# A change to a kernel

A Trainium2 kernel in raw Bass. Each change is traced through the code before it is run; then its result is given, and at the end why.

## The inputs

The reference program's inputs, by name, type and shape:

~~~text
x: float32 [8, 256, 128]
condB_deltat: float32 [8]
itok_B_0_15: int32 [8]
L0_cond_amplitudes: float32 [64]
L0_cond_frequencies: float32 [64]
L0_attn_ln_w: float32 [2, 128]
L0_attn_ln_b: float32 [2, 128]
L0_attn_Wk: float32 [2, 128, 128]
L0_attn_Wv: float32 [2, 128, 128]
L0_attn_Wr: float32 [2, 128, 128]
L0_attn_Wo: float32 [2, 128, 128]
L0_cond2_weight: float32 [16, 128, 128]
L0_cond2_bias: float32 [16, 128]
L0_ffn_wg: float32 [128, 8]
L0_ffn_w1: float32 [8, 128, 512]
L0_ffn_b1: float32 [8, 512]
L0_ffn_w2: float32 [8, 512, 128]
L0_ffn_b2: float32 [8, 128]
~~~

## The kernel

This version passes the check below. Parts that the changes do not touch are left out, as marked.

~~~python
from contextlib import ExitStack
import concourse.bass as bass
from concourse import mybir
ALU = mybir.AluOpType
ACT = mybir.ActivationFunctionType
AX_X = mybir.AxisListType.X
F32 = mybir.dt.float32
BF16 = mybir.dt.bfloat16
I32 = mybir.dt.int32
B, S, D = 8, 256, 128
J = 4
Q = 4
BT = B * S // Q
NL = 2
E, DFF = 8, 512
FC = DFF // D
NCAT = 16
NTOK = B * S
CAP = int(1.25 * NTOK / E)
SLOTS = E * CAP
PAIRS = E // 2
PC = 2 * CAP // 128
CHUNKS = [range(CAP // 128), range(CAP // 128, PC)]
REM = 128 - CAP % 128
LAST_ORDER = [0, 1, 3, 2, 4]
ROW = 2 * D + 2
GATE, TOK = 2 * D, 2 * D + 1
NOBODY = 1 << 20
DECAY = 0.95
EPS = 1e-5
WARM = 57
HALF = 2
NSTEP = Q * NL
TURNS = Q + 9
P_LNW, P_LNB, P_B1, P_B2, P_BIAS = 0, NL, 2 * NL, 2 * NL + E * FC, 2 * NL + E * FC + E
NPAR = P_BIAS + NCAT
R_DT, R_AMP, R_FREQ = 0, Q, Q + 1
NROT = Q + 2
TWO_PI = 6.283185307179586
C1 = 6.28125
C2 = TWO_PI - C1
PI_IN = 3.1415925
ROUND = 12582912.0
def build(nc, x, rot_par, itok, params, wqkv, w_cat, wg, w1, w2, b2_last, out):
    ctx = ExitStack()
    with ctx:
        def sb(name, shape, dt=F32):
            return ctx.enter_context(nc.sbuf_tensor(name, shape, dt))
        def sem(name):
            return ctx.enter_context(nc.semaphore(name))
        slots = nc.dram_tensor("slots", (SLOTS + NTOK, ROW), F32).ap()
# ... lines 52 to 56 left out
        wcat = sb("wcat", [128, B, D])
# ... lines 58 to 61 left out
        identf = sb("identf", [128, 128])
        before = sb("before", [128, 128], BF16)
# ... lines 64 to 80 left out
        cat_sel = sb("cat_sel", [128, B, NCAT])
        bias = sb("bias", [128, B])
        ang = sb("ang", [128, Q])
        turns = sb("turns", [128, 2, Q])
# ... lines 85 to 89 left out
        asn = sb("asn", [128, Q])
        sx = sb("sx", [128, Q, BT])
        h = sb("h", [128, Q, J, D])
        xh = sb("xh", [128, Q, J, D])
        stats = sb("stats", [128, NSTEP, J, 6])
        mv = sb("mv", [128, NSTEP, J, 2])
        veps = sb("veps", [128, NSTEP, J])
        rstd = sb("rstd", [128, NSTEP, J])
        nmean = sb("nmean", [128, NSTEP, J - HALF])
        shift = sb("shift", [128, NSTEP, J - HALF])
        nrm = sb("nrm", [128, 2, J, D])
        xn = sb("xn", [128, 2, BT])
        vs = sb("vs", [128, 2, BT])
        th = sb("th", [128, 2, BT])
        kv = sb("kv", [128, 2, BT])
        st = sb("st", [128, 2, BT])
        y = sb("y", [128, 2, BT])
        x1t = sb("x1t", [128, 2, BT])
        yt = sb("yt", [128, 2, BT])
        rows = sb("rows", [128, Q, J, ROW])
        lmax = sb("lmax", [128, Q, J])
        ldif = sb("ldif", [128, Q, J, E])
# ... lines 112 to 118 left out
        pos = sb("pos", [128, Q, J])
        ofs = sb("ofs", [128, Q, J])
        kept = sb("kept", [128, Q, J])
        slot = sb("slot", [128, Q, J], I32)
        got = sb("got", [128, PAIRS, PC, ROW])
        gt = sb("gt", [128, 2, 2 * CAP])
        hid = sb("hid", [128, 2, FC, CAP])
        ot = sb("ot", [128, 2, 2 * CAP])
        res_b2 = sb("res_b2", [128, 2, D])
        fin = sb("fin", [128, PAIRS, PC, D])
        bank = [ctx.enter_context(nc.psum_tensor(f"bank{i}", [128, 512], F32)) for i in range(8)]
        psT, psK, psV, psR, psO, psX, psY, psS = bank
        logits = psS[:, 0:J * E].rearrange("p (j e) -> p j e", j=J)
        before_ps = psV[:, 0:J * E].rearrange("p (j e) -> p j e", j=J)
        x_in = [sem(f"x_in{q}") for q in range(Q)]
        rot_in, tok_in, par_in, wg_in = sem("rot_in"), sem("tok_in"), sem("par_in"), sem("wg_in")
        wt_in = [sem(f"wt_in{l}") for l in range(NL)]
        wcat_in = [sem(f"wcat_in{b}") for b in range(B)]
        w1_in = [sem(f"w1_in{i}") for i in range(PAIRS)]
        w2_in = [sem(f"w2_in{i}") for i in range(PAIRS)]
        slots_empty = sem("slots_empty")
        zeroed, ident_ok, tri_ok, consts_ok, iotas_ok = (sem("zeroed"), sem("ident_ok"), sem("tri_ok"),
                                                         sem("consts_ok"), sem("iotas_ok"))
        empty_ok, tables_ok, wrow_ok, bias_ok, cat_step = (sem("empty_ok"), sem("tables_ok"), sem("wrow_ok"),
                                                           sem("bias_ok"), sem("cat_step"))
        ang_step, angles_ok, sin_ok, cos_step, amp_ok, rot_ok = (sem("ang_step"), sem("angles_ok"), sem("sin_ok"),
                                                                 sem("cos_step"), sem("amp_ok"), sem("rot_ok"))
        sx_ok, h_ok = sem("sx_ok"), sem("h_ok")
        nmean_ok, shift_ok, nrm_a, nrm_v = sem("nmean_ok"), sem("shift_ok"), sem("nrm_a"), sem("nrm_v")
        stat_step, mv_ok, veps_ok, rstd_ok, tp_ok, xn_ok = (
            sem("stat_step"), sem("mv_ok"), sem("veps_ok"), sem("rstd_ok"), sem("tp_ok"), sem("xn_ok"))
        v_mm, r_mm, k_mm, vs_ok, th_ok, kv_ok, st_ok, y_ok, wo_ok, res_ok, xh_ok = (
            sem("v_mm"), sem("r_mm"), sem("k_mm"), sem("vs_ok"), sem("th_ok"), sem("kv_ok"), sem("st_ok"),
            sem("y_ok"), sem("wo_ok"), sem("res_ok"), sem("xh_ok"))
        x1_tp, x1t_ok, lin_ok, yt_ok, yrow_tp, yrow_ok, logit_ok = (
            sem("x1_tp"), sem("x1t_ok"), sem("lin_ok"), sem("yt_ok"), sem("yrow_tp"), sem("yrow_ok"), sem("logit_ok"))
        lmax_ok, ldif_ok, lexp_ok, lsum_ok, gate_ok, key_ok, kmax_ok, hot_ok = (
            sem("lmax_ok"), sem("ldif_ok"), sem("lexp_ok"), sem("lsum_ok"), sem("gate_ok"), sem("key_ok"),
            sem("kmax_ok"), sem("hot_ok"))
        base_ok, before_ok, sel_ok, pos_ok, ofs_ok, kept_ok, slot_ok = (
            sem("base_ok"), sem("before_ok"), sem("sel_ok"),
            sem("pos_ok"), sem("ofs_ok"), sem("kept_ok"), sem("slot_ok"))
        scattered, out_first = sem("scattered"), sem("out_first")
# ... lines 162 to 170 left out
        def hid_parts(e):
            return [FC * e + fc for fc in range(FC)]
        block = ctx.enter_context(nc.Block())
        @block.sync
        def _(sp):
# ... lines 176 to 193 left out
            for q in range(Q):
                sp.wait_ge(res_ok, Q + q + 1)
                sp.dma_start(out_q[q], rows[:, q, :, D:2 * D]).then_inc(out_first, 16)
            sp.wait_ge(scattered, 16 * Q * J)
            for i in range(PAIRS):
# ... lines 199 to 201 left out
        def _(pool):
# ... lines 203 to 209 left out
            pool.iota(trashi[:, :, :], pattern=[[BT, Q], [1, J]], base=SLOTS, channel_multiplier=J
                      ).then_inc(iotas_ok, 1)
            pool.memset(identf[:, :], 0.0).then_inc(zeroed, 1)
            pool.wait_ge(zeroed, 1)
            pool.affine_select(out=identf[:, :], in_=identf[:, :], compare_op=ALU.not_equal, fill=1.0, base=0,
# ... lines 215 to 218 left out
            def power(n):
                pool.wait_ge(mv_ok, J * (n + 1))
                pool.tensor_scalar(veps[:, n, :], mv[:, n, :, 1], EPS, None, ALU.add).then_inc(veps_ok, 1)
                pool.tensor_scalar(nmean[:, n, :], mv[:, n, HALF:J, 0], -1.0, None, ALU.mult).then_inc(nmean_ok, 1)
                pool.wait_ge(veps_ok, n + 1)
                if n == 0:
                    pool.wait_ge(consts_ok, 1)
                pool.tensor_tensor(rstd[:, n, :], veps[:, n, :], mhalf[:, :], ALU.pow).then_inc(rstd_ok, 1)
                pool.wait_ge(rstd_ok, n + 1)
                pool.wait_ge(nmean_ok, n + 1)
                pool.tensor_tensor(shift[:, n, :], nmean[:, n, :], rstd[:, n, HALF:J], ALU.mult).then_inc(shift_ok, 1)
            def gather_maps(b):
                pool.indirect_dma_start(wcat[:, b, :], None, w_cat,
                                        bass.IndirectOffsetOnAxis(ap=wrow[:, b:b + 1], axis=0)
                                        ).then_inc(wcat_in[b], 16)
            def add_x(q):
                pool.wait_ge(res_ok, q + 1)
                pool.tensor_tensor(xh[:, q, :, :], h[:, q, :, :],
                                   xt[:, q, :].rearrange("p (j d) -> p j d", j=J), ALU.add).then_inc(xh_ok, 1)
# ... lines 238 to 243 left out
            pool.memset(before[:, :], 1.0).then_inc(zeroed, 1)
            pool.tensor_copy(identb[:, :], identf[:, :]).then_inc(consts_ok, 1)
            pool.memset(onesb[:, :], 1.0).then_inc(consts_ok, 1)
            pool.memset(warm[:, :], 1.0).then_inc(consts_ok, 1)
# ... lines 248 to 252 left out
            pool.wait_ge(wrow_ok, 1)
            for n in range(Q, NSTEP):
                power(n)
                add_x(n - Q)
                gather_maps(2 * (n - Q))
                gather_maps(2 * (n - Q) + 1)
            def scatter(q):
                pool.wait_ge(slot_ok, q + 1)
                pool.wait_ge(gate_ok, q + 1)
                pool.wait_ge(yrow_ok, q + 1)
                if q == 0:
                    pool.wait_ge(slots_empty, 16 * PAIRS)
                    pool.wait_ge(iotas_ok, 4 + Q)
                for j in range(J):
                    pool.indirect_dma_start(slots, bass.IndirectOffsetOnAxis(ap=slot[:, q, j:j + 1], axis=0),
                                            rows[:, q, j, :], None).then_inc(scattered, 16)
            for q in range(Q):
                scatter(q)
            pool.wait_ge(out_first, 16 * Q)
            for i in range(PAIRS):
                for n, c in enumerate(LAST_ORDER if i == PAIRS - 1 else range(PC)):
                    pool.wait_ge(fin_ok, PC * i + n + 1)
                    pool.indirect_dma_start(
# ... lines 276 to 279 left out
        def _(act):
# ... lines 281 to 284 left out
            for q in range(Q):
                act.wait_ge(x_in[q], 16)
                act.activation(sx[:, q, :], xt[:, q, :], ACT.Copy, scale=asn[:, q:q + 1]).then_inc(sx_ok, 1)
            act.preload_act_table(ACT.Exp)
            def normalize(n):
                act.wait_ge(shift_ok, n + 1)
                act.wait_ge(rstd_ok, n + 1)
                if n < Q:
                    act.wait_ge(h_ok, n + 1)
                else:
                    act.wait_ge(res_ok, n - Q + 1)
                if n >= 2:
                    act.wait_ge(tp_ok, n - 1)
                for j in range(HALF, J):
                    last = act.activation(nrm[:, n % 2, j, :], h[:, n % Q, j, :], ACT.Identity,
                                          bias=shift[:, n, j - HALF:j - HALF + 1], scale=rstd[:, n, j:j + 1])
                last.then_inc(nrm_a, 1)
            def evac_xn(n):
                l = n // Q
                act.wait_ge(tp_ok, n + 1)
                if n == 0:
                    act.wait_ge(par_in, 16)
                if n >= 2:
                    act.wait_ge(k_mm, n - 1)
                act.activation(xn[:, n % 2, :].rearrange("d (p j) -> d j p", j=J),
                               psT[:, :].rearrange("d (j p) -> d j p", j=J), ACT.Identity,
                               bias=par[:, P_LNB + l:P_LNB + l + 1], scale=par[:, P_LNW + l:P_LNW + l + 1]
                               ).then_inc(xn_ok, 1)
            def evac_vr(n):
                act.wait_ge(v_mm, n + 1)
                if n >= 2:
                    act.wait_ge(kv_ok, n - 1)
                act.activation(vs[:, n % 2, :], psV[:, :], ACT.Copy, scale=0.5 * (1.0 - DECAY)).then_inc(vs_ok, 1)
                act.wait_ge(r_mm, n + 1)
                if n >= 2:
                    act.wait_ge(y_ok, n - 1)
                act.activation(th[:, n % 2, :], psR[:, :], ACT.Tanh, scale=0.5).then_inc(th_ok, 1)
            def post_x1t(q):
                act.wait_ge(x1_tp, q + 1)
                if q >= 2:
                    act.wait_ge(lin_ok, 2 * q - 2)
                act.activation(x1t[:, q % 2, :], psT[:, :], ACT.Copy).then_inc(x1t_ok, 1)
            def post_yt(q):
                if q == 0:
                    act.wait_ge(bias_ok, 1)
                if q >= 2:
                    act.wait_ge(logit_ok, q - 1)
                for b2 in range(2):
                    act.wait_ge(lin_ok, 2 * q + b2 + 1)
                    part = [t.rearrange("d (j b f) -> d b j f", j=J, b=2)[:, b2]
                            for t in (yt[:, q % 2, :], (psY, psO)[b2][:, :])]
                    last = act.activation(part[0], part[1], ACT.Identity, bias=bias[:, 2 * q + b2:2 * q + b2 + 1])
                last.then_inc(yt_ok, 1)
            def post_rows(q):
                act.wait_ge(yrow_tp, q + 1)
                act.activation(rows[:, q, :, 0:D], psX[:, :].rearrange("p (j d) -> p j d", j=J), ACT.Copy
                               ).then_inc(yrow_ok, 1)
            def post_exp(q):
                act.wait_ge(ldif_ok, q + 1)
                act.activation(lexp[:, q, :, :], ldif[:, q, :, :], ACT.Exp).then_inc(lexp_ok, 1)
            for t in range(TURNS):
                if 0 <= t - 8 < Q:
                    post_rows(t - 8)
                if t < NSTEP:
                    normalize(t)
                if 0 <= t - 1 < NSTEP:
                    evac_vr(t - 1)
                if 0 <= t - 7 < Q:
                    post_x1t(t - 7)
                    post_yt(t - 7)
                if 0 <= t - 8 < Q:
                    post_exp(t - 8)
                if t < NSTEP:
                    evac_xn(t)
            def gather_t(i):
                act.wait_ge(g_tp, i + 1)
                if i >= 2:
                    act.wait_ge(hid_mm, 2 * FC * (i - 1))
                act.activation(gt[:, i % 2, 0:512], bank[0][:, :], ACT.Copy).then_inc(gt_a, 1)
            def relu(e, parts=None):
                for n in parts or hid_parts(e)[0::2]:
                    act.wait_ge(hid_mm, n + 1)
                    if e >= 2:
                        act.wait_ge(out_mm, e - 1)
                    act.activation(hid[:, e % 2, n % FC, :], bank[2 + n % 3][:, 0:CAP], ACT.Relu,
                                   bias=par[:, P_B1 + n:P_B1 + n + 1]).then_inc(hid_a, 1)
            def out_t(e):
                act.wait_ge(out_mm, e + 1)
                if e >= 4:
                    act.wait_ge(o_tp, 2 * (e // 2) - 2)
                w = REM if e == E - 1 else CAP
                act.activation(ot[:, (e // 2) % 2, (e % 2) * CAP:(e % 2) * CAP + w], bank[5][:, 0:w], ACT.Identity,
                               bias=par[:, P_B2 + e:P_B2 + e + 1]).then_inc(ot_ok, 1)
            gather_t(0)
            for e in range(E - 1):
# ... lines 380 to 385 left out
            out_t(E - 2)
            relu(E - 1, [FC * (E - 1) + 2])
            out_t(E - 1)
        @block.tensor
        def _(pe):
            def transposes(n):
                pe.wait_ge(nrm_v, n + 1)
                pe.wait_ge(nrm_a, n + 1)
                if n == 0:
                    pe.wait_ge(ident_ok, 1)
                else:
                    pe.wait_ge(xn_ok, n)
                if n == NSTEP - 1:
                    pe.wait_ge(x1t_ok, 1)
                for j in range(J):
                    last = pe.transpose(psT[:, j * 128:(j + 1) * 128], nrm[:, n % 2, j, :], identf[:, :])
                last.then_inc(tp_ok, 1)
            def project_vr(n):
                l = n // Q
                if n % Q == 0:
                    pe.wait_ge(wt_in[l], 16)
                pe.wait_ge(xn_ok, n + 1)
                if n >= 1:
                    pe.wait_ge(vs_ok, n)
                pe.matmul(psV[:, :], wt[:, l, 1, :], xn[:, n % 2, :], start=True, stop=True).then_inc(v_mm, 1)
                if n >= 1:
                    pe.wait_ge(th_ok, n)
                pe.matmul(psR[:, :], wt[:, l, 2, :], xn[:, n % 2, :], start=True, stop=True).then_inc(r_mm, 1)
            def project_k(n):
                l = n // Q
                if n >= 1:
                    pe.wait_ge(kv_ok, n)
                pe.matmul(psK[:, :], wt[:, l, 0, :], xn[:, n % 2, :], start=True, stop=True).then_inc(k_mm, 1)
            def mix_out(n):
                l = n // Q
                pe.wait_ge(y_ok, n + 1)
                if n >= 1:
                    pe.wait_ge(res_ok, n)
                if n > Q:
                    pe.wait_ge(yt_ok, n - Q)
                yj = y[:, n % 2, :].rearrange("d (p j) -> d j p", j=J)
                for j in range(J):
                    last = pe.matmul(psO[:, j * 128:(j + 1) * 128], yj[:, j, :], wt[:, l, 3, :], start=True, stop=True)
                last.then_inc(wo_ok, 1)
            def post_x1(q):
                pe.wait_ge(res_ok, Q + q + 1)
                if q >= 1:
                    pe.wait_ge(xn_ok, NSTEP)
                    pe.wait_ge(x1t_ok, q)
                for j in range(J):
                    last = pe.transpose(psT[:, j * 128:(j + 1) * 128], rows[:, q, j, D:2 * D], identf[:, :])
                last.then_inc(x1_tp, 1)
            def post_linear(q):
                pe.wait_ge(x1t_ok, q + 1)
                if q >= 1:
                    pe.wait_ge(yt_ok, q)
                for b2 in range(2):
                    pe.wait_ge(wcat_in[2 * q + b2], 16)
                    part = [t.rearrange("d (j b f) -> d b j f", j=J, b=2)[:, b2]
                            for t in ((psY, psO)[b2][:, :], x1t[:, q % 2, :])]
                    pe.matmul(part[0], wcat[:, 2 * q + b2, :], part[1], start=True, stop=True).then_inc(lin_ok, 1)
            def post_gate(q):
                pe.wait_ge(yt_ok, q + 1)
                if q >= 1:
                    pe.wait_ge(yrow_ok, q)
                for j in range(J):
                    last = pe.transpose(psX[:, j * 128:(j + 1) * 128], yt[:, q % 2, j * 128:(j + 1) * 128],
                                        identf[:, :])
                last.then_inc(yrow_tp, 1)
                if q == 0:
                    pe.wait_ge(wg_in, 16)
                else:
                    pe.wait_ge(ldif_ok, q)
                for j in range(J):
                    last = pe.matmul(logits[:, j, :], yt[:, q % 2, j * 128:(j + 1) * 128], wg_sb[:, :],
                                     start=True, stop=True)
                last.then_inc(logit_ok, 1)
            def post_before(q):
                if q == 0:
                    pe.wait_ge(vs_ok, NSTEP)
                    pe.wait_ge(tri_ok, 1)
                    pe.wait_ge(consts_ok, 4)
                else:
                    pe.wait_ge(sel_ok, q)
                for n in range(q * J):
                    pe.matmul(before_ps[:, :, :], onesb[:, :],
                              hot[:, n // J, n % J, :].unsqueeze(1).to_broadcast([128, J, E]),
                              start=(n == 0), stop=False)
                pe.wait_ge(hot_ok, q + 1)
                for j in range(J):
                    last = pe.matmul(before_ps[:, :, :], before[:, :],
                                     hot[:, q, j, :].unsqueeze(1).to_broadcast([128, J, E]),
                                     start=(q == 0 and j == 0), stop=(j == J - 1))
                    if j + 1 < J:
                        pe.matmul(before_ps[:, j + 1:J, :], identb[:, :],
                                  hot[:, q, j, :].unsqueeze(1).to_broadcast([128, J - 1 - j, E]),
                                  start=False, stop=False, skip_group_check=True)
                last.then_inc(before_ok, 1)
            for t in range(TURNS):
                if 0 <= t - 9 < Q:
                    post_before(t - 9)
                if 0 <= t - 3 < NSTEP:
                    mix_out(t - 3)
                if 0 <= t - 8 < Q:
                    post_gate(t - 8)
                if 0 <= t - 1 < NSTEP:
                    project_vr(t - 1)
                if 0 <= t - 7 < Q:
                    post_x1(t - 7)
                if 0 <= t - 1 < NSTEP:
                    project_k(t - 1)
                if 0 <= t - 7 < Q:
                    post_linear(t - 7)
                if t < NSTEP:
                    transposes(t)
            def gather_t(i):
                pe.wait_ge(in_got[i], 16)
                if i >= 1:
                    pe.wait_ge(gt_a, i)
                    pe.wait_ge(gt_v, i)
                for c in range(PC):
                    last = pe.transpose(bank[c // 4][:, (c % 4) * 128:(c % 4 + 1) * 128], got[:, i, c, 0:D],
                                        identf[:, :])
                last.then_inc(g_tp, 1)
            def hidden(e, parts=None):
                i = e // 2
                if e % 2 == 0:
                    pe.wait_ge(w1_in[i], 16)
                    pe.wait_ge(gt_a, i + 1)
                    pe.wait_ge(gt_v, i + 1)
                for n in parts or hid_parts(e):
                    if n >= 3:
                        pe.wait_ge(hid_v if (n - 3) % 2 else hid_a, (n - 3) // 2 + 1)
                    pe.matmul(bank[2 + n % 3][:, 0:CAP], w1_sb[:, e, (n % FC) * 128:(n % FC + 1) * 128],
                              gt[:, i % 2, (e % 2) * CAP:(e % 2 + 1) * CAP], start=True, stop=True
                              ).then_inc(hid_mm, 1)
            def outer(e, width=CAP):
                if e % 2 == 0:
                    pe.wait_ge(w2_in[e // 2], 16)
                if e >= 1:
                    pe.wait_ge(ot_ok, e)
                for n in hid_parts(e):
                    pe.wait_ge(hid_v if n % 2 else hid_a, n // 2 + 1)
                    last = pe.matmul(bank[5][:, 0:width], w2_sb[:, e, n % FC, :], hid[:, e % 2, n % FC, 0:width],
                                     start=(n % FC == 0), stop=(n % FC == FC - 1))
                last.then_inc(out_mm, 1)
            def direct(c):
                first = c * 128 - CAP
                for n in hid_parts(E - 1):
                    pe.wait_ge(hid_v if n % 2 else hid_a, n // 2 + 1)
                    last = pe.matmul(bank[c - 3][:, 0:D], hid[:, (E - 1) % 2, n % FC, first:first + 128],
                                     w2_sb[:, E - 1, n % FC, :], start=(n % FC == 0), stop=(n % FC == FC - 1))
                last.then_inc(direct_mm, 1)
            def back(e):
                i = e // 2
                pe.wait_ge(ot_ok, e + 1)
                if i >= 1:
                    pe.wait_ge(fin_ok, PC * (i - 1) + CHUNKS[e % 2][-1] + 1)
                for n, c in enumerate(CHUNKS[e % 2][:1] if e == E - 1 else CHUNKS[e % 2]):
                    last = pe.transpose(bank[6 + e % 2][:, n * 128:(n + 1) * 128],
                                        ot[:, i % 2, c * 128:(c + 1) * 128], identf[:, :])
                last.then_inc(o_tp, 1)
            for _n in range(WARM):
                pe.matmul(psY[:, :], onesb[:, :], warm[:, :], start=True, stop=True)
            gather_t(0)
            hidden(0)
# ... lines 552 to 569 left out
        def _(dve):
            steps = {}
            def link(ins, s):
                steps[s.name] = steps.get(s.name, 0) + 1
                ins.then_inc(s, 1)
                dve.wait_ge(s, steps[s.name])
# ... lines 576 to 592 left out
            def rotate(q):
                half = BT // 2
                hq = h[:, q, :, :].rearrange("p j d -> p (j d)")
                dve.wait_ge(sx_ok, q + 1)
                dve.scalar_tensor_tensor(hq[:, 0:half], xt[:, q, 0:half], ac[:, q:q + 1], sx[:, q, half:BT],
                                         ALU.mult, ALU.subtract)
                dve.scalar_tensor_tensor(hq[:, half:BT], xt[:, q, half:BT], ac[:, q:q + 1], sx[:, q, 0:half],
                                         ALU.mult, ALU.add).then_inc(h_ok, 1)
            def norm_stats(n):
                q = n % Q
                if n < Q:
                    dve.wait_ge(h_ok, q + 1)
                else:
                    dve.wait_ge(res_ok, q + 1)
                for j in range(J):
                    dve.bn_stats(stats[:, n, j, :], h[:, q, j, :]).then_inc(stat_step, 1)
                for j in range(J):
                    dve.wait_ge(stat_step, J * n + j + 1)
                    dve.bn_aggr(mv[:, n, j, :], stats[:, n, j, :]).then_inc(mv_ok, 1)
            def normalize(n):
                dve.wait_ge(rstd_ok, n + 1)
                if n >= 2:
                    dve.wait_ge(tp_ok, n - 1)
                for j in range(HALF):
                    last = dve.tensor_scalar(nrm[:, n % 2, j, :], h[:, n % Q, j, :], mv[:, n, j, 0:1],
                                             rstd[:, n, j:j + 1], ALU.subtract, ALU.mult)
                last.then_inc(nrm_v, 1)
            def times(n):
                dve.wait_ge(k_mm, n + 1)
                dve.wait_ge(vs_ok, n + 1)
                dve.tensor_tensor(kv[:, n % 2, :], psK[:, :], vs[:, n % 2, :], ALU.mult).then_inc(kv_ok, 1)
            def scan(n):
                dve.wait_ge(kv_ok, n + 1)
                if n == 0:
                    dve.wait_ge(tables_ok, 2)
                dve.tensor_tensor_scan(st[:, n % 2, :], decay[:, :], kv[:, n % 2, :], 0.0, ALU.mult, ALU.add
                                       ).then_inc(st_ok, 1)
            def gate_y(n):
                dve.wait_ge(st_ok, n + 1)
                dve.wait_ge(th_ok, n + 1)
                if n >= 2:
                    dve.wait_ge(wo_ok, n - 1)
                dve.scalar_tensor_tensor(y[:, n % 2, :], th[:, n % 2, :], 1.0, st[:, n % 2, :], ALU.add, ALU.mult
                                         ).then_inc(y_ok, 1)
            def residual(n):
                q = n % Q
                dve.wait_ge(wo_ok, n + 1)
                ps = psO[:, :].rearrange("p (j d) -> p j d", j=J)
                if n < Q:
                    dve.wait_ge(nrm_a, n + 1)
                    dve.tensor_tensor(h[:, q, :, :], ps, h[:, q, :, :], ALU.add).then_inc(res_ok, 1)
                else:
                    dve.wait_ge(xh_ok, q + 1)
                    dve.tensor_tensor(rows[:, q, :, D:2 * D], ps, xh[:, q, :, :], ALU.add).then_inc(res_ok, 1)
            def tables():
                dve.memset(decay[:, :], DECAY).then_inc(tables_ok, 1)
                dve.wait_ge(tables_ok, 1)
                dve.memset(decay[:, :].rearrange("p (b t) -> p b t", b=2)[:, :, 0:1], 0.0).then_inc(tables_ok, 1)
            def category():
                dve.wait_ge(iotas_ok, 4)
                dve.wait_ge(tok_in, 16)
                dve.tensor_copy(rowf[:, :], rowi[:, :])
                dve.tensor_copy(catf[:, :, :], cati[:, :, :])
                dve.tensor_copy(rank[:, :, :], ranki[:, :, :])
                dve.tensor_copy(trash[:, :, :], trashi[:, :, :])
                link(dve.tensor_copy(idf[:, :], tok_id[:, :]), cat_step)
                dve.tensor_scalar(wrow[:, :], idf[:, :], float(D), rowf[:, 0:1], ALU.mult, ALU.add
                                  ).then_inc(wrow_ok, 1)
                link(dve.tensor_tensor(cat_hot[:, :, :], catf[:, :, :],
                                       idf[:, :].unsqueeze(2).to_broadcast([128, B, NCAT]), ALU.is_equal), cat_step)
                dve.wait_ge(par_in, 16)
                link(dve.tensor_tensor(cat_sel[:, :, :], cat_hot[:, :, :],
                                       par[:, P_BIAS:P_BIAS + NCAT].unsqueeze(1).to_broadcast([128, B, NCAT]),
                                       ALU.mult), cat_step)
                dve.tensor_reduce(bias[:, :], cat_sel[:, :, :], AX_X, ALU.add).then_inc(bias_ok, 1)
            def gate_max(q):
                dve.wait_ge(logit_ok, q + 1)
                dve.tensor_reduce(lmax[:, q, :], logits, AX_X, ALU.max).then_inc(lmax_ok, 1)
            def gate_dif(q):
                dve.wait_ge(lmax_ok, q + 1)
                dve.tensor_tensor(ldif[:, q, :, :], logits, lmax[:, q, :].unsqueeze(2).to_broadcast([128, J, E]),
                                  ALU.subtract).then_inc(ldif_ok, 1)
            def gate_key(q):
                dve.wait_ge(ldif_ok, q + 1)
                dve.scalar_tensor_tensor(key[:, q, :, :], ldif[:, q, :, :], 0.0, rank[:, :, :],
                                         ALU.is_ge, ALU.mult).then_inc(key_ok, 1)
            def gate_first(q):
                dve.wait_ge(key_ok, q + 1)
                dve.tensor_reduce(kmax[:, q, :], key[:, q, :, :], AX_X, ALU.max).then_inc(kmax_ok, 1)
            def gate_hot(q):
                dve.wait_ge(kmax_ok, q + 1)
                dve.tensor_tensor(hot[:, q, :, :], key[:, q, :, :],
                                  kmax[:, q, :].unsqueeze(2).to_broadcast([128, J, E]), ALU.is_equal
                                  ).then_inc(hot_ok, 1)
                dve.scalar_tensor_tensor(base[:, q, :], kmax[:, q, :], -float(CAP), trash[:, q, :],
                                         ALU.mult, ALU.subtract).then_inc(base_ok, 1)
            def gate_sum(q):
                dve.wait_ge(lexp_ok, q + 1)
                dve.tensor_reduce(lsum[:, q, :], lexp[:, q, :, :], AX_X, ALU.add).then_inc(lsum_ok, 1)
            def gate_value(q):
                dve.wait_ge(lsum_ok, q + 1)
                dve.reciprocal(rows[:, q, :, GATE], lsum[:, q, :]).then_inc(gate_ok, 1)
            def place_sel(q):
                dve.wait_ge(before_ok, q + 1)
                dve.wait_ge(hot_ok, q + 1)
                dve.tensor_tensor(sel[:, q, :, :], before_ps, hot[:, q, :, :], ALU.mult).then_inc(sel_ok, 1)
            def place_pos(q):
                dve.wait_ge(sel_ok, q + 1)
                dve.tensor_reduce(pos[:, q, :], sel[:, q, :, :], AX_X, ALU.add).then_inc(pos_ok, 1)
            def place_ofs(q):
                dve.wait_ge(pos_ok, q + 1)
                dve.wait_ge(base_ok, q + 1)
                dve.scalar_tensor_tensor(ofs[:, q, :], pos[:, q, :], float(SLOTS), base[:, q, :],
                                         ALU.add, ALU.add).then_inc(ofs_ok, 1)
            def place_kept(q):
                dve.wait_ge(ofs_ok, q + 1)
                dve.scalar_tensor_tensor(kept[:, q, :], pos[:, q, :], float(CAP), ofs[:, q, :],
                                         ALU.is_lt, ALU.mult).then_inc(kept_ok, 1)
            def place_slot(q):
                dve.wait_ge(kept_ok, q + 1)
                dve.tensor_tensor(slot[:, q, :], kept[:, q, :], trash[:, q, :], ALU.add).then_inc(slot_ok, 1)
            for t in range(TURNS):
                att, mixed, summed = t < NSTEP, 0 <= t - 2 < NSTEP, 0 <= t - 3 < NSTEP
                gated, placed = 0 <= t - 8 < Q, 0 <= t - 9 < Q
                if t < Q:
                    rotate(t)
                if att:
                    norm_stats(t)
                if t == 1:
                    tables()
                if t == 3:
                    category()
                if placed:
                    gate_sum(t - 9)
                    place_sel(t - 9)
                    gate_value(t - 9)
                    place_pos(t - 9)
                if summed:
                    residual(t - 3)
                if placed:
                    place_ofs(t - 9)
                if mixed:
                    times(t - 2)
                if gated:
                    gate_max(t - 8)
                if gated:
                    gate_dif(t - 8)
                if placed:
                    place_kept(t - 9)
                if mixed:
                    scan(t - 2)
                if placed:
                    place_slot(t - 9)
                if gated:
                    gate_key(t - 8)
                if att:
                    normalize(t)
                if gated:
                    gate_first(t - 8)
                    gate_hot(t - 8)
                if mixed:
                    gate_y(t - 2)
            def gather_t(i):
                dve.wait_ge(g_tp, i + 1)
                if i >= 2:
                    dve.wait_ge(hid_mm, 2 * FC * (i - 1))
                dve.tensor_copy(gt[:, i % 2, 512:2 * CAP], bank[1][:, 0:2 * CAP - 512]).then_inc(gt_v, 1)
            def relu(e, parts=None):
                for n in parts or hid_parts(e)[1::2]:
                    dve.wait_ge(hid_mm, n + 1)
                    if e >= 2:
                        dve.wait_ge(out_mm, e - 1)
                    dve.tensor_scalar(hid[:, e % 2, n % FC, :], bank[2 + n % 3][:, 0:CAP],
                                      par[:, P_B1 + n:P_B1 + n + 1], 0.0, ALU.add, ALU.max).then_inc(hid_v, 1)
            def finish_direct(c):
                dve.wait_ge(direct_mm, c - 2)
                dve.wait_ge(res_b2_ok, c - 2)
                dve.scalar_tensor_tensor(fin[:, PAIRS - 1, c, :], bank[c - 3][:, 0:D],
                                         got[:, PAIRS - 1, c, GATE:GATE + 1], res_b2[:, c - 3, :], ALU.mult, ALU.add
                                         ).then_inc(fin_ok, 1)
            def finish(e):
                i = e // 2
                dve.wait_ge(o_tp, e + 1)
                dve.wait_ge(rest_got[i], 16)
                for n, c in enumerate(CHUNKS[e % 2][:1] if e == E - 1 else CHUNKS[e % 2]):
                    dve.scalar_tensor_tensor(fin[:, i, c, :], bank[6 + e % 2][:, n * 128:(n + 1) * 128],
                                             got[:, i, c, GATE:GATE + 1], got[:, i, c, D:2 * D], ALU.mult, ALU.add
                                             ).then_inc(fin_ok, 1)
# ... lines 781 to 799 left out
def kernel(**inputs):
# ... lines 801 to 804 left out
    def cols(v):
        return v.reshape(-1, D).T
    laid = {
        "x": a["x"].reshape(Q * 128, BT),
        "rot_par": np.concatenate([
            np.repeat(a["condB_deltat"].reshape(Q, 2).T, S // J, axis=0),
            np.tile(a["L0_cond_amplitudes"], 2)[:, None],
            np.tile(a["L0_cond_frequencies"], 2)[:, None]], axis=1),
# ... lines 813 to 825 left out
    for name, v in laid.items():
        v = np.ascontiguousarray(v)
        arrays[name] = v
        args.append(nc.dram_tensor(name, v.shape, mybir.dt.from_np(v.dtype), kind="ExternalInput").ap())
    out = nc.dram_tensor("out", (NTOK, D), F32, kind="ExternalOutput").ap()
# ... lines 831 to 834 left out
~~~

## The check

Each version is built for the chip and then run in the instruction-level simulator with its race detector on. The run must end, and the outputs must be finite and agree with the reference within bounds. A version can fail by a data race, a semaphore race, a deadlock, NaN or inf, wrong values, a read of memory that it has not written, or a refusal by the build. The simulator fills memory that was never written with NaN and refuses most reads of bytes that still belong to an earlier tile.

## Change 1, to the kernel above

~~~diff
--- before.py
+++ after.py
@@ -128,8 +128,9 @@
         fin = sb("fin", [128, PAIRS, PC, D])
         bank = [ctx.enter_context(nc.psum_tensor(f"bank{i}", [128, 512], F32)) for i in range(8)]
         psT, psK, psV, psR, psO, psX, psY, psS = bank
+        lin_ps = [t[:, BT // 2:BT].rearrange("d (j f) -> d j f", j=J) for t in (psY, psS)]
         logits = psS[:, 0:J * E].rearrange("p (j e) -> p j e", j=J)
-        before_ps = psV[:, 0:J * E].rearrange("p (j e) -> p j e", j=J)
+        before_ps = psS[:, J * E:2 * J * E].rearrange("p (j e) -> p j e", j=J)
         x_in = [sem(f"x_in{q}") for q in range(Q)]
         rot_in, tok_in, par_in, wg_in = sem("rot_in"), sem("tok_in"), sem("par_in"), sem("wg_in")
         wt_in = [sem(f"wt_in{l}") for l in range(NL)]
@@ -310,11 +311,12 @@
                                psT[:, :].rearrange("d (j p) -> d j p", j=J), ACT.Identity,
                                bias=par[:, P_LNB + l:P_LNB + l + 1], scale=par[:, P_LNW + l:P_LNW + l + 1]
                                ).then_inc(xn_ok, 1)
-            def evac_vr(n):
+            def evac_v(n):
                 act.wait_ge(v_mm, n + 1)
                 if n >= 2:
                     act.wait_ge(kv_ok, n - 1)
                 act.activation(vs[:, n % 2, :], psV[:, :], ACT.Copy, scale=0.5 * (1.0 - DECAY)).then_inc(vs_ok, 1)
+            def evac_r(n):
                 act.wait_ge(r_mm, n + 1)
                 if n >= 2:
                     act.wait_ge(y_ok, n - 1)
@@ -323,39 +325,53 @@
                 act.wait_ge(x1_tp, q + 1)
                 if q >= 2:
                     act.wait_ge(lin_ok, 2 * q - 2)
-                act.activation(x1t[:, q % 2, :], psT[:, :], ACT.Copy).then_inc(x1t_ok, 1)
+                act.activation(x1t[:, q % 2, :], psX[:, :], ACT.Copy).then_inc(x1t_ok, 1)
             def post_yt(q):
                 if q == 0:
                     act.wait_ge(bias_ok, 1)
                 if q >= 2:
                     act.wait_ge(logit_ok, q - 1)
+                    act.wait_ge(yrow_tp, q - 1)
                 for b2 in range(2):
                     act.wait_ge(lin_ok, 2 * q + b2 + 1)
-                    part = [t.rearrange("d (j b f) -> d b j f", j=J, b=2)[:, b2]
-                            for t in (yt[:, q % 2, :], (psY, psO)[b2][:, :])]
-                    last = act.activation(part[0], part[1], ACT.Identity, bias=bias[:, 2 * q + b2:2 * q + b2 + 1])
+                    part = yt[:, q % 2, :].rearrange("d (j b f) -> d b j f", j=J, b=2)[:, b2]
+                    last = act.activation(part, lin_ps[b2], ACT.Identity, bias=bias[:, 2 * q + b2:2 * q + b2 + 1])
                 last.then_inc(yt_ok, 1)
             def post_rows(q):
                 act.wait_ge(yrow_tp, q + 1)
-                act.activation(rows[:, q, :, 0:D], psX[:, :].rearrange("p (j d) -> p j d", j=J), ACT.Copy
+                act.activation(rows[:, q, :, 0:D], psT[:, :].rearrange("p (j d) -> p j d", j=J), ACT.Copy
                                ).then_inc(yrow_ok, 1)
             def post_exp(q):
                 act.wait_ge(ldif_ok, q + 1)
                 act.activation(lexp[:, q, :, :], ldif[:, q, :, :], ACT.Exp).then_inc(lexp_ok, 1)
-            for t in range(TURNS):
-                if 0 <= t - 8 < Q:
-                    post_rows(t - 8)
-                if t < NSTEP:
-                    normalize(t)
-                if 0 <= t - 1 < NSTEP:
-                    evac_vr(t - 1)
-                if 0 <= t - 7 < Q:
-                    post_x1t(t - 7)
-                    post_yt(t - 7)
-                if 0 <= t - 8 < Q:
-                    post_exp(t - 8)
-                if t < NSTEP:
-                    evac_xn(t)
+            for t in range(NSTEP - 1):
+                normalize(t)
+                if t >= 1:
+                    evac_v(t - 1)
+                    evac_r(t - 1)
+                evac_xn(t)
+            post_x1t(0)
+            normalize(7)
+            post_yt(0)
+            evac_v(6)
+            evac_r(6)
+            evac_xn(7)
+            post_exp(0)
+            evac_v(7)
+            post_rows(0)
+            post_x1t(1)
+            evac_r(7)
+            post_yt(1)
+            post_exp(1)
+            post_x1t(2)
+            post_rows(1)
+            post_yt(2)
+            post_x1t(3)
+            post_exp(2)
+            post_rows(2)
+            post_yt(3)
+            post_exp(3)
+            post_rows(3)
             def gather_t(i):
                 act.wait_ge(g_tp, i + 1)
                 if i >= 2:
@@ -395,12 +411,10 @@
                     pe.wait_ge(ident_ok, 1)
                 else:
                     pe.wait_ge(xn_ok, n)
-                if n == NSTEP - 1:
-                    pe.wait_ge(x1t_ok, 1)
                 for j in range(J):
                     last = pe.transpose(psT[:, j * 128:(j + 1) * 128], nrm[:, n % 2, j, :], identf[:, :])
                 last.then_inc(tp_ok, 1)
-            def project_vr(n):
+            def project_v(n):
                 l = n // Q
                 if n % Q == 0:
                     pe.wait_ge(wt_in[l], 16)
@@ -408,6 +422,8 @@
                 if n >= 1:
                     pe.wait_ge(vs_ok, n)
                 pe.matmul(psV[:, :], wt[:, l, 1, :], xn[:, n % 2, :], start=True, stop=True).then_inc(v_mm, 1)
+            def project_r(n):
+                l = n // Q
                 if n >= 1:
                     pe.wait_ge(th_ok, n)
                 pe.matmul(psR[:, :], wt[:, l, 2, :], xn[:, n % 2, :], start=True, stop=True).then_inc(r_mm, 1)
@@ -421,8 +437,6 @@
                 pe.wait_ge(y_ok, n + 1)
                 if n >= 1:
                     pe.wait_ge(res_ok, n)
-                if n > Q:
-                    pe.wait_ge(yt_ok, n - Q)
                 yj = y[:, n % 2, :].rearrange("d (p j) -> d j p", j=J)
                 for j in range(J):
                     last = pe.matmul(psO[:, j * 128:(j + 1) * 128], yj[:, j, :], wt[:, l, 3, :], start=True, stop=True)
@@ -430,10 +444,9 @@
             def post_x1(q):
                 pe.wait_ge(res_ok, Q + q + 1)
                 if q >= 1:
-                    pe.wait_ge(xn_ok, NSTEP)
                     pe.wait_ge(x1t_ok, q)
                 for j in range(J):
-                    last = pe.transpose(psT[:, j * 128:(j + 1) * 128], rows[:, q, j, D:2 * D], identf[:, :])
+                    last = pe.transpose(psX[:, j * 128:(j + 1) * 128], rows[:, q, j, D:2 * D], identf[:, :])
                 last.then_inc(x1_tp, 1)
             def post_linear(q):
                 pe.wait_ge(x1t_ok, q + 1)
@@ -441,17 +454,20 @@
                     pe.wait_ge(yt_ok, q)
                 for b2 in range(2):
                     pe.wait_ge(wcat_in[2 * q + b2], 16)
-                    part = [t.rearrange("d (j b f) -> d b j f", j=J, b=2)[:, b2]
-                            for t in ((psY, psO)[b2][:, :], x1t[:, q % 2, :])]
-                    pe.matmul(part[0], wcat[:, 2 * q + b2, :], part[1], start=True, stop=True).then_inc(lin_ok, 1)
+                    part = x1t[:, q % 2, :].rearrange("d (j b f) -> d b j f", j=J, b=2)[:, b2]
+                    pe.matmul(lin_ps[b2], wcat[:, 2 * q + b2, :], part, start=True, stop=True).then_inc(lin_ok, 1)
+            def post_yrow(q):
+                pe.wait_ge(yt_ok, q + 1)
+                if q == 0:
+                    pe.wait_ge(xn_ok, NSTEP)
+                else:
+                    pe.wait_ge(yrow_ok, q)
+                for j in range(J):
+                    last = pe.transpose(psT[:, j * 128:(j + 1) * 128], yt[:, q % 2, j * 128:(j + 1) * 128],
+                                        identf[:, :])
+                last.then_inc(yrow_tp, 1)
             def post_gate(q):
                 pe.wait_ge(yt_ok, q + 1)
-                if q >= 1:
-                    pe.wait_ge(yrow_ok, q)
-                for j in range(J):
-                    last = pe.transpose(psX[:, j * 128:(j + 1) * 128], yt[:, q % 2, j * 128:(j + 1) * 128],
-                                        identf[:, :])
-                last.then_inc(yrow_tp, 1)
                 if q == 0:
                     pe.wait_ge(wg_in, 16)
                 else:
@@ -462,7 +478,6 @@
                 last.then_inc(logit_ok, 1)
             def post_before(q):
                 if q == 0:
-                    pe.wait_ge(vs_ok, NSTEP)
                     pe.wait_ge(tri_ok, 1)
                     pe.wait_ge(consts_ok, 4)
                 else:
@@ -481,23 +496,45 @@
                                   hot[:, q, j, :].unsqueeze(1).to_broadcast([128, J - 1 - j, E]),
                                   start=False, stop=False, skip_group_check=True)
                 last.then_inc(before_ok, 1)
-            for t in range(TURNS):
-                if 0 <= t - 9 < Q:
-                    post_before(t - 9)
-                if 0 <= t - 3 < NSTEP:
+            for t in range(NSTEP - 1):
+                if t >= 3:
                     mix_out(t - 3)
-                if 0 <= t - 8 < Q:
-                    post_gate(t - 8)
-                if 0 <= t - 1 < NSTEP:
-                    project_vr(t - 1)
-                if 0 <= t - 7 < Q:
-                    post_x1(t - 7)
-                if 0 <= t - 1 < NSTEP:
+                if t >= 1:
+                    project_v(t - 1)
+                    project_r(t - 1)
                     project_k(t - 1)
-                if 0 <= t - 7 < Q:
-                    post_linear(t - 7)
-                if t < NSTEP:
-                    transposes(t)
+                transposes(t)
+            mix_out(4)
+            project_v(6)
+            post_x1(0)
+            project_r(6)
+            post_linear(0)
+            project_k(6)
+            transposes(7)
+            post_gate(0)
+            mix_out(5)
+            project_v(7)
+            post_before(0)
+            post_yrow(0)
+            post_x1(1)
+            project_r(7)
+            post_linear(1)
+            project_k(7)
+            mix_out(6)
+            post_gate(1)
+            post_x1(2)
+            post_before(1)
+            post_yrow(1)
+            post_linear(2)
+            mix_out(7)
+            post_gate(2)
+            post_x1(3)
+            post_before(2)
+            post_yrow(2)
+            post_linear(3)
+            post_gate(3)
+            post_yrow(3)
+            post_before(3)
             def gather_t(i):
                 pe.wait_ge(in_got[i], 16)
                 if i >= 1:
@@ -711,47 +748,59 @@
             def place_slot(q):
                 dve.wait_ge(kept_ok, q + 1)
                 dve.tensor_tensor(slot[:, q, :], kept[:, q, :], trash[:, q, :], ALU.add).then_inc(slot_ok, 1)
-            for t in range(TURNS):
-                att, mixed, summed = t < NSTEP, 0 <= t - 2 < NSTEP, 0 <= t - 3 < NSTEP
-                gated, placed = 0 <= t - 8 < Q, 0 <= t - 9 < Q
+            def gate_choice(q):
+                gate_key(q)
+                gate_first(q)
+                gate_hot(q)
+            def place(q):
+                place_sel(q)
+                gate_sum(q)
+                place_pos(q)
+                gate_value(q)
+                place_ofs(q)
+                place_kept(q)
+                place_slot(q)
+            for t in range(NSTEP):
                 if t < Q:
                     rotate(t)
-                if att:
-                    norm_stats(t)
+                norm_stats(t)
                 if t == 1:
                     tables()
                 if t == 3:
                     category()
-                if placed:
-                    gate_sum(t - 9)
-                    place_sel(t - 9)
-                    gate_value(t - 9)
-                    place_pos(t - 9)
-                if summed:
+                if t >= 3:
                     residual(t - 3)
-                if placed:
-                    place_ofs(t - 9)
-                if mixed:
+                if t >= 2:
                     times(t - 2)
-                if gated:
-                    gate_max(t - 8)
-                if gated:
-                    gate_dif(t - 8)
-                if placed:
-                    place_kept(t - 9)
-                if mixed:
                     scan(t - 2)
-                if placed:
-                    place_slot(t - 9)
-                if gated:
-                    gate_key(t - 8)
-                if att:
-                    normalize(t)
-                if gated:
-                    gate_first(t - 8)
-                    gate_hot(t - 8)
-                if mixed:
+                normalize(t)
+                if t >= 2:
                     gate_y(t - 2)
+            times(6)
+            gate_max(0)
+            scan(6)
+            gate_dif(0)
+            gate_choice(0)
+            residual(5)
+            place(0)
+            gate_y(6)
+            times(7)
+            residual(6)
+            gate_max(1)
+            scan(7)
+            gate_dif(1)
+            gate_choice(1)
+            gate_y(7)
+            place(1)
+            residual(7)
+            gate_max(2)
+            gate_dif(2)
+            gate_choice(2)
+            place(2)
+            gate_max(3)
+            gate_dif(3)
+            gate_choice(3)
+            place(3)
             def gather_t(i):
                 dve.wait_ge(g_tp, i + 1)
                 if i >= 2:
~~~

### Trace

1. The diff, in order.
   - Aliases: `lin_ps` is new, columns 256:512 of psY and psS. `before_ps` moves from psV to psS columns 32:64. `logits` stays in psS columns 0:32.
   - ACT: `evac_vr` is split into `evac_v` and `evac_r`. `post_x1t` reads psX and `post_rows` reads psT. `post_yt` reads `lin_ps` and gains `yrow_tp >= q-1`. The turn loop becomes an explicit list.
   - PE: `transposes(7)` loses its `x1t_ok` wait, `mix_out` its `yt_ok` wait, `post_x1` its `xn_ok` wait and `post_before(0)` its `vs_ok` wait. `post_yrow` is split from `post_gate` and writes psT. `post_linear` writes `lin_ps`. The order is explicit.
   - DVE: `gate_choice` and `place` bundle existing calls. The order is explicit.

2. Shapes. `lin_ps[b2]` is [128, 4, 64], which is 256 fp32 columns at byte 1024 of a 2 KiB bank, so it stays inside one bank. `part` of x1t and yt is [128, 4, 64] as well. `before_ps` is 32 columns. Matmul output is fp32 into PSUM, and ACT and DVE both read PSUM. The operands are legal.

3. Which removed waits still matter?
   - `transposes(7)` wrote psT after x1t had been read from it. x1t now comes from psX, and psT is guarded by `xn_ok >= 7`.
   - `mix_out` protected psO from the linear output, which is now in psY and psS.
   - `post_x1` now writes psX, guarded by `x1t_ok >= q`. psX has no other user in this phase.
   - `post_before(0)` protected psV, which it no longer uses.
   - `post_yrow(0)` writes psT behind `xn_ok >= 8`, and later calls wait for `yrow_ok >= q`.
   
   These removals close.

4. Buffers with two slots. x1t[0] is rewritten by `post_x1t(2)` behind `lin_ok >= 2`, so both readers of q=0 are done. yt[0] is rewritten by `post_yt(2)` behind `logit_ok >= 1` and `yrow_tp >= 1`, which covers the gate and the row transposes. xn[1] for n=7 waits `k_mm >= 6`; K is the last of the three projections of step 5. th[1] waits `y_ok >= 6`.

5. Do the three explicit orders deadlock?
   - PE `mix_out(4)` needs y_ok 5, given by DVE t=6. `post_x1(0)` needs res_ok 5, given by `residual(4)` at DVE t=7. `post_linear(0)` needs ACT `post_x1t(0)`, placed right after `evac_xn(6)`.
   - `transposes(7)` needs nrm_a 8, and ACT `normalize(7)` precedes `post_yt(0)`. `post_gate(0)` needs yt_ok 1. DVE then reaches hot_ok 1, which `post_before(0)` needs.
   - `residual(5)` needs wo_ok 6 from `mix_out(5)`, ahead of `post_before(0)`. `place(0)` needs before_ok 1 and lexp_ok 1, both available.
   - `post_x1(1)` needs res_ok 6. `times(7)` needs k_mm 8, and `project_k(7)` needs only kv_ok 7. `mix_out(6)` needs y_ok 7, from `gate_y(6)`. `residual(6)` needs wo_ok 7.
   - `post_gate(1)`, `post_before(1)`, `place(1)`, `mix_out(7)` (y_ok 8), `residual(7)` and `post_x1(3)` (res_ok 8) chain forward. The q=2 and q=3 tails do too.
   
   No cycle appears.

6. Accumulation flags in the shared bank. By the Trainium skill's PSUM page, `first_mm` clears has_written over the whole bank on the written quadrants. Does a gate or linear start split a `before` group? For q=1 the group is 4 ones-matmuls, the first with `start=(n == 0)`, then the four `before` matmuls with three identity matmuls between them. All are issued consecutively inside `post_before(1)`. The logits and linear matmuls never continue a group and clear bits without altering data. Values stay right.

7. Byte overlap in psS. Columns 0:32 are rewritten behind `ldif_ok >= q`, 32:64 behind `sel_ok >= q`, and 256:512 behind `yt_ok >= q`. The byte ranges are disjoint and each is guarded. The bank is another matter: the Trainium skill's PSUM page requires guarding by bank × quadrant, because two engines in one bank × quadrant collide even on disjoint columns. All three ranges span all 128 partitions.

8. Is `post_before(0)` ordered against logits reads? `gate_max(0)` and `gate_dif(0)` precede hot_ok 1, which PE awaits. Is `post_gate(0)` ordered against the ACT read of the linear result? It waits yt_ok 1. Both close.

9. Is DVE `place_sel(0)`, reading psS 32:64, ordered against PE `post_linear(1)`, writing psS 256:512? PE after `post_before(0)` passes these waits:
   - `post_yrow(0)`: yt_ok 1, xn_ok 8.
   - `post_x1(1)`: res_ok 6, x1t_ok 1.
   - `project_r(7)`: th_ok 7.
   - `post_linear(1)`: x1t_ok 2, yt_ok 1, wcat_in[2] and [3].
   
   res_ok 6 comes from `residual(5)`, which DVE issues before `place(0)`. x1t_ok 2 follows ACT `evac_v(7)` (kv_ok 6), `post_rows(0)` (yrow_tp 1) and x1_tp 2. None of these comes from an instruction at or after `place_sel(0)`. The first PE wait on sel_ok is in `post_before(1)`, later. So nothing orders the DVE read of bank 7 against the PE write of bank 7.

10. Does a later wait help the other pairs? `post_gate(1)` follows `mix_out(6)` with y_ok 7, and `gate_y(6)` comes after `place(0)`, so that one is ordered. `post_linear(2)` against `place_sel(1)`: its chain has sel_ok 1, hot_ok 2, res_ok 7, x1t_ok 3 and yt_ok 2, none after `place_sel(1)`; open. `post_gate(2)` follows y_ok 8, but `gate_y(7)` precedes `place(1)`; open too. `post_linear(3)` has res_ok 8 through `post_x1(3)`, which covers `place(1)` but not `place_sel(2)`; open. The ACT read of `lin_ps[1]` in `post_yt(1)` is likewise unordered with `place_sel(0)`.

11. Likely timing. `place_sel(0)` is a 32-element operation that starts at before_ok 1. PE must first do eight transposes, a projection and the psY half, with an ACT copy between. Actual overlap is therefore improbable, and values would probably be right. The separation is by duration only; no semaphore gives it. In the earlier code `before_ps` sat in psV, with no other use after the last vs, so the exposure is new.

12. The tail. `gather_t(0)` rewrites psT after in_got[0]. The scatters await yrow_ok, but the load that sets in_got is in left-out lines; the printed `sp.wait_ge(scattered, 16 * Q * J)` precedes the per-pair loop, which closes it as far as printed. Bank 7 is reused after slot_ok, hence after `place_sel(3)`.

13. Weighing. No deadlock, wrong index or byte overlap was found. The standing fault is the bank-7 sharing of step 9, first met between `post_linear(1)` and `place_sel(0)`, and repeated in step 10. A detector judging order by bank should report it. One that looks only at bytes or at actual overlap in time could let the version through. The forecast is a data race of the PSUM bank kind.

Verdict before the run: it fails with a data race (chance of passing: 27 in 100).

### Result

The version failed with a data race.

~~~text
PsumBankConflict: PSUM bank conflict (core 0): PE WRITE(bank7) and the earlier DVE READ(bank7) both use PSUM bank 7, partitions 0-31, and nothing orders them: the earlier instruction is DVE instruction #144 and engine PE is only synchronized with DVE instructions through #143.
Prior Instruction I-1487 : DVE TensorTensor wait:S[hot_ok]>=1 out=[dt.float32@sel_set:[[128, 128], [1, 32]]] in=[dt.float32@bank7_set+32:[[512, 128], [1, 32]], dt.bfloat16@hot_set:[[128, 128], [1, 32]]] op=AluOpType.mult  update:S[sel_ok]++1
Current Instruction I-800 :  PE Matmult wait:S[wcat_in3]>=16 out=[dt.float32@bank7_set+256:[[512, 128], [1, 256]]] in=[dt.float32@x1t_set+576:[[1024, 128], [128, 4], [1, 64]], dt.float32@wcat_set+384:[[1024, 128], [1, 128]]] start_tensor_calc=True stop_tensor_calc=True tile_size=(128, 128) tile_position=(0, 0)  update:S[lin_ok]++1
~~~

## Trying a fix

Step 9 found it: I-800 is `post_linear(1)` writing bank7 columns 256:512; I-1487, DVE #144, is `place_sel(0)`, while PE is synchronized only through #143. Returning `before_ps` to psV with its `vs_ok` guard also separates `post_before(1)`'s early ones-matmuls from psS logits reads, which a linear-only `sel_ok` wait would miss.

~~~diff
--- before.py
+++ after.py
@@ -131,5 +131,5 @@
         lin_ps = [t[:, BT // 2:BT].rearrange("d (j f) -> d j f", j=J) for t in (psY, psS)]
         logits = psS[:, 0:J * E].rearrange("p (j e) -> p j e", j=J)
-        before_ps = psS[:, J * E:2 * J * E].rearrange("p (j e) -> p j e", j=J)
+        before_ps = psV[:, 0:J * E].rearrange("p (j e) -> p j e", j=J)
         x_in = [sem(f"x_in{q}") for q in range(Q)]
         rot_in, tok_in, par_in, wg_in = sem("rot_in"), sem("tok_in"), sem("par_in"), sem("wg_in")
@@ -479,4 +479,5 @@
             def post_before(q):
                 if q == 0:
+                    pe.wait_ge(vs_ok, NSTEP)
                     pe.wait_ge(tri_ok, 1)
                     pe.wait_ge(consts_ok, 4)
~~~

In psV, `vs_ok >= 8` orders the last ACT read and `sel_ok >= q` each DVE read before the next write. In psS, `hot_ok` orders logits reads before the next linear write, and `yt_ok` orders ACT reads before the logits write. The restored wait is satisfiable: `project_v(7)` precedes `post_before(0)`, and `evac_v(7)` precedes `post_rows(0)`. A hidden fault in the reordered tail or left-out lines is the smaller remaining risk. Chance of passing: 88 in 100.

The patched version passed the check.

The pass confirms that returning `before_ps` to psV with `vs_ok` >= 8 removes the reported conflict; it was not run on a chip. Both hunks are a cure: a separate bank, and a real wait for the last ACT read of psV. They give up the move of `before_ps` into psS and the early start of `post_before(0)`. Neither hunk was tested alone, and no run reported the conflict of the ones-matmuls.

## Why change 1 failed

The rule that decides the case is in the Trainium skill's PSUM page: two engines using one bank and quadrant must be ordered, even on disjoint columns. In the passing kernel `before_ps` lay in psV, which nothing else used between the last `vs` and the expert phase, and the linear output was in psY and psO.

On a chip an overlap raises `PSUM_COLLISION` and can corrupt the read, by the same page. Only durations keep the two apart; whether they would overlap was not run.

The trace in hindsight. The forecast was right, and step 9 decided it.

Step 8 is incomplete: it tests `post_before(0)` only. In `post_before(1)` the four ones-matmuls come before the `hot_ok` 2 wait. The newest DVE fact PE holds there is `res_ok` 7 from `residual(6)`, which DVE issues before `gate_max(1)`, so they are unordered with `gate_max(1)` and `gate_dif(1)` reading psS. The same holds for q = 2 and q = 3. The trace missed this second conflict, and no run reported it; it follows from the code.

Step 10 leaves out `post_gate(3)` against `place_sel(2)`: `res_ok` 8 and `ldif_ok` 3 both come from instructions before that read, so the pair is open as well. In the patched version `before_ps` is in psV, so none of these pairs shares a bank any more. The failing run settles the doubt in step 13: the detector judges by bank and order. Step 11's timing is a guess, not run. Its claim that psV had no other use after the last `vs` is too wide: `hidden` later writes `bank[2]`, which is psV, after `gather_t(0)` has waited for `in_got[0]`. This does not touch the reported conflict. Step 12 rests partly on left-out lines.

To carry over. When PSUM regions are packed into one bank, pair every engine's access to that bank with every other engine's access that shares a quadrant with it, disjoint columns included, and find the chain of semaphores that orders each pair. Repeat this for q ≥ 1, where matmuls may be issued ahead of the wait that protects q = 0.
